# A change to a kernel

A Trainium2 kernel in raw Bass. Each change is traced through the code before it is run; then its result is given, and at the end why.

## The inputs

From the reference program:

~~~python
kernel_name = 'mk_xattn_ffn_d4_seqx_r8_d59ff1'
~~~

The reference program's inputs, by name, type and shape:

~~~text
x: float32 [4, 256, 128]
ctx_1024: float32 [4, 64, 128]
fside_SxS2_0: float32 [256, 64]
mask_BxS_bf1: bool [4, 256]
L0_xattn_Wq: float32 [128, 128]
L0_xattn_Wk: float32 [128, 128]
L0_xattn_Wv: float32 [128, 128]
L0_xattn_Wo: float32 [128, 128]
L0_ffn_Wr: float32 [128, 8]
L0_ffn_W1: float32 [8, 128, 512]
L0_ffn_W2: float32 [8, 512, 128]
L1_xattn_fm_w: float32 [8, 8]
L1_xattn_fm_b: float32 [8]
L1_xattn_fc_w: float32 [128, 256]
L1_xattn_fc_b: float32 [128]
L1_ffn_gate_w: float32 [16, 128]
L1_ffn_Wg: float32 [16, 512, 128]
L1_ffn_Wu: float32 [16, 512, 128]
L1_ffn_Wd: float32 [16, 128, 512]
L1_ffn_Sg: float32 [256, 128]
L1_ffn_Su: float32 [256, 128]
L1_ffn_Sd: float32 [128, 256]
L2_xattn_W_q: float32 [128, 128]
L2_xattn_W_k: float32 [128, 128]
L2_xattn_W_v: float32 [128, 128]
L2_xattn_W_o: float32 [128, 128]
L2_ffn_Wr: float32 [128, 16]
L2_ffn_Wg: float32 [16, 128, 64]
L2_ffn_Wu: float32 [16, 128, 64]
L2_ffn_Wd: float32 [16, 64, 128]
L2_ffn_Sg: float32 [128, 128]
L2_ffn_Su: float32 [128, 128]
L2_ffn_Sd: float32 [128, 128]
L3_xattn_Wq: float32 [16, 128, 64]
L3_xattn_Wk: float32 [16, 128, 64]
L3_xattn_Wv: float32 [16, 128, 64]
L3_xattn_Wo: float32 [1024, 128]
L3_ffn_router_w: float32 [8, 128]
L3_ffn_gate_w: float32 [8, 352, 128]
L3_ffn_up_w: float32 [8, 352, 128]
L3_ffn_down_w: float32 [8, 128, 352]
~~~

## The kernel

This version passes the check below. Parts that the changes do not touch are left out, as marked.

~~~python
import math
from contextlib import ExitStack
import concourse.bass as bass
from concourse import mybir
ALU = mybir.AluOpType
ACT = mybir.ActivationFunctionType
AX = mybir.AxisListType
F32 = mybir.dt.float32
BF16 = mybir.dt.bfloat16
I32 = mybir.dt.int32
U8 = mybir.dt.uint8
P = 128
D = 128
TOK = 1024
T = TOK // P
B = 4
KEYS = 64
BK = B * KEYS
H = 16
PAIRS = H // 2
HALF = TOK // 2
# ... lines 22 to 25 left out
E = [8, 16, 16, 8]
CAP = [320, 128]
CREDIT = 2
# ... lines 29 to 32 left out
F3_UNIT = 2 * F3_I + 3 * 128
BLOCKS = 15
WMAX = 3 * 512
def build(nc, x_in, ctxT, fside, qmask, aw0, aw1, fmT, fmb, fcb, aw2, aw3,
          wr0, wr1, wr2, wr3, fw0, fw1, fw2, fw3, sh1, sh2, out):
    with ExitStack() as ctx:
        def sb(name, shape, dt=F32):
            return ctx.enter_context(nc.sbuf_tensor(name, shape, dt))
        sems = {}
        def S(name):
            if name not in sems:
                sems[name] = ctx.enter_context(nc.semaphore(name.replace(" ", "_")))
            return sems[name]
        bank = [ctx.enter_context(nc.psum_tensor(f"bank{i}", [P, 512], F32)) for i in range(8)]
# ... lines 47 to 53 left out
        neghalf = sb("neghalf", [P, T])
        ident = sb("ident", [P, P])
# ... lines 56 to 65 left out
        rev = sb("rev", [P, 16])
        zero_bf = sb("zero_bf", [P, 512], BF16)
# ... lines 68 to 96 left out
        PT = sb("PT", [P, 2, 2, 512])
# ... lines 98 to 102 left out
        table_try = sb("table_try", [P, 1])
# ... lines 104 to 130 left out
        rp = sb("rp", [P, T * 16])
        rq = sb("rq", [P, T * 16])
        rk = sb("rk", [P, T * 16])
        r1 = sb("r1", [P, T * 16])
        r2 = sb("r2", [P, T * 16])
# ... lines 136 to 150 left out
        hh = PT[:, :, :, :].rearrange("p a b n -> p (a b) n")
        yT = sb("yT", [P, 2, 512])
# ... lines 153 to 157 left out
        xgr = sb("xgr", [P, 4, D + 16])
# ... lines 159 to 165 stand in the diff
        small = [v.rearrange("p (t e c) -> p t e c", t=T, e=e) for v, e in ((kblk_bf[:, 1, 0:T * 8 * 16], 8), (lg_bf[:, 0, 0:T * P], 16))]
        large = [v.rearrange("p (t e c) -> p t e c", t=T, e=e) for v, e in ((kblk_bf[:, 0, 0:T * 8 * 24], 8), (kblk_bf[:, 0, :], 16))]
        b_num = lg_bf[:, 1, :].rearrange("p (t s k e c) -> p t s k e c", t=T, s=2, k=2, e=4)
        a_num = [v.rearrange("p (t e c) -> p t e c", t=T, e=16) for v in (kblk_bf[:, 1, 0:T * P], lg_bf[:, 1, 0:T * P])]
# ... lines 170 to 172 left out
        idx = sb("idx", [P, 16], I32)
        second = sb("second", [P, T * 8])
        tile_of = sb("tile_of", [P, T * 8])
# ... lines 176 to 180 left out
        spread0 = sb("spread0", [96, 2, 8, 16])
# ... lines 182 to 187 stand in the diff
            return xgr0[rows, b, cols] if b < 15 else xgr0_last[rows, b - 15, cols]
# ... lines 189 to 191 left out
        ysum = lg[:, :, :, :].rearrange("p j h k -> p (j h k)").rearrange("p (c t d) -> p c t d", c=2, t=T)
        ident_bf = sb("ident_bf", [P, P], BF16)
        pair_of = sb("pair_of", [48, 8, 2, 64], BF16)
        gparts = sb("gparts", [P, T, 48], BF16)
        gT3 = sb("gT3", [48, TOK], BF16)
        pair_id = kblk[0:48, 0, :].rearrange("p (u s m) -> p u s m", u=8, s=2)
        rowd = nc.dram_tensor("rows1", (TOK, D + 16), F32, kind="Internal").ap()
        rowd0 = nc.dram_tensor("rows0", (TOK, D + 8), F32, kind="Internal").ap()
        yd = nc.dram_tensor("choices0", (2 * TOK, D), F32, kind="Internal").ap()
        xd = nc.dram_tensor("residual1", (TOK, D), F32, kind="Internal").ap()
        xd_odd = nc.dram_tensor("residual1_odd", (TOK, D), F32, kind="Internal").ap()
        rowd3 = nc.dram_tensor("rows3", (TOK, 2 * D), F32, kind="Internal").ap()
        slots = Vb[:, 0:BLOCKS * 2 * D].rearrange("p (b c) -> p b c", b=BLOCKS)
        rowpad = sb("rowpad", [P, D])
        yrows = lg[:, :, :, :].rearrange("p j h k -> p (j h k)")[:, 0:BLOCKS * P].rearrange("p (b d) -> p b d", b=BLOCKS)
# ... lines 207 to 214 left out
        num3 = kblk_bf[:, 1, 0:T * 2 * BLOCKS].rearrange("p (t k b) -> p t k b", t=T, k=2)
# ... lines 216 to 221 left out
        eoff = sb("eoff", [P, BLOCKS], I32)
# ... lines 223 to 225 left out
        pos = sb("pos", [P, T], I32)
# ... lines 227 to 245 left out
        def _(sp):
# ... lines 247 to 265 left out
                sp.dma_start(unit_view(layer, slot), fw[layer][u]).then_inc(S(f"w_in{slot}"), 16)
# ... lines 267 to 279 stand in the diff
            sp.dma_start(rowd0_t[:, :, D:D + 8], rq[:, 0:NP[0]].rearrange("p (t e) -> p t e", t=T)).then_inc(S("rows_in"), 16)
# ... lines 281 to 285 left out
                load_weights(1, u, u)
# ... lines 287 to 298 stand in the diff
            sp.dma_start(rowd_t[:, :, D:D + 16], rq[:, :].rearrange("p (t e) -> p t e", t=T)).then_inc(S("rows_in"), 16)
            sp.wait_ge(S("x_shared"), 2)
            sp.dma_start(xd_t, x[:, :, :]).then_inc(S("x_stored"), 16)
# ... lines 302 to 306 left out
            for u in range(2):
# ... lines 308 to 314 stand in the diff
                sp.dma_start(ysum[:, 0, half, :], xd_odd_t[:, half, :]).then_inc(S(landed), 16)
            sp.wait_ge(S("attn_done"), 3)
            for e in range(5, 8):
                sp.dma_start(w3[:, e * F3_UNIT:(e + 1) * F3_UNIT], fw3[e]).then_inc(S("w3_in"), 16)
            for u in range(2, 8):
                sp.wait_ge(S("down2"), done_value(2, u - 2))
                load_weights(2, u, u % 2)
# ... lines 322 to 328 stand in the diff
            sp.dma_start(rowd3_t[:, :, 0:D], xn[:, :, :]).then_inc(S("rows_in"), 16)
            sp.wait_ge(S("out_done"), 16 * BLOCKS)
        @block.gpsimd
        def _(pool):
            step = [0]
            def chain(ins):
                ins.then_inc(S("pool_step"), 1)
                step[0] += 1
                pool.wait_ge(S("pool_step"), step[0])
            chain(pool.memset(neghalf[:, :], -0.5))
            chain(pool.memset(ident[:, :], 0.0))
            chain(pool.affine_select(out=ident[:, :], in_=ident[:, :], compare_op=ALU.not_equal, fill=1.0,
                                     base=0, pattern=[[-1, P]], channel_multiplier=1))
            chain(pool.memset(hm8[:, :], 1.0))
            chain(pool.affine_select(out=hm8[:, :], in_=hm8[:, :], compare_op=ALU.is_ge, fill=0.0,
                                     base=0, pattern=[[-8, 16]], channel_multiplier=1))
            pool.affine_select(out=hm8[:, :], in_=hm8[:, :], compare_op=ALU.is_ge, fill=0.0,
                               base=7, pattern=[[8, 16]], channel_multiplier=-1).then_inc(S("const"), 1)
            pool.wait_ge(S("const"), 1)
            def later_constants():
                pool.memset(rowpad[:, :], 0.0).then_inc(S("rowpad"), 1)
# ... lines 350 to 356 stand in the diff
                chain(pool.iota(blk_row[:, :], pattern=[[1, BLOCKS]], base=0, channel_multiplier=0, allow_small_or_imprecise_dtypes=True))
                chain(pool.memset(ones_row[:, :], 1.0))
                chain(pool.memset(zero_bf[:, :], 0.0))
                chain(pool.memset(ones_bf[:, :], 1.0))
                chain(pool.affine_select(out=tri_bf[:, :], in_=ones_bf[:, :], compare_op=ALU.is_ge, fill=0.0,
                                         base=0, pattern=[[1, P]], channel_multiplier=-1))
# ... lines 363 to 371 left out
                for m, nd in ((hm16, 16), (hm64, 64)):
                    nh = P // nd
                    chain(pool.memset(m[:, :], 1.0))
                    chain(pool.affine_select(out=m[:, :], in_=m[:, :], compare_op=ALU.is_ge, fill=0.0,
                                             base=0, pattern=[[-nd, nh]], channel_multiplier=1))
                    chain(pool.affine_select(out=m[:, :], in_=m[:, :], compare_op=ALU.is_ge, fill=0.0,
                                             base=nd - 1, pattern=[[nd, nh]], channel_multiplier=-1))
# ... lines 379 to 489 left out
        def _(pe):
# ... lines 491 to 581 left out
            def attention(layer):
# ... lines 583 to 637 left out
                for t in range(-2, T + 1):
# ... lines 639 to 653 left out
                        values(G0 + t - back, (t - back) % 2, (t - back) // 2)
# ... lines 655 to 661 stand in the diff
                pe.wait_ge(S("less"), 1)
# ... lines 663 to 824 left out
            def search(layer):
# ... lines 826 to 841 left out
                keep_busy(10, 0)
            def keep_busy(n, free):
                for _ in range(n):
                    pe.matmul(bank[free][:, :], zero_bf[:, 0:P], zero_bf[:, :], start=True, stop=True)
# ... lines 846 to 874 stand in the diff
# ... lines 875 to 895 left out
                def up(s):
                    e, m = divmod(s, 4)
                    if m == 0:
                        pe.wait_ge(S(f"w_in{e % 4}"), 16 * (e // 4 + 1))
                        pe.wait_ge(S("x_Tc"), e + 1)
                    if s >= 2:
                        pe.wait_ge(S("x_h"), s - 1)
                    cols = slice((e % 2) * CAP[0], (e % 2 + 1) * CAP[0])
                    pe.matmul(bank[s % 2][:, 0:CAP[0]], wring[:, e % 4, m * P:(m + 1) * P], xgT0[:, (e // 2) % 2, cols],
                              start=True, stop=True).then_inc(S("x_up"), 1)
                def down(s):
                    e, m = divmod(s, 4)
                    pe.wait_ge(S("x_h"), s + 1)
                    if m == 0 and e >= 2:
                        pe.wait_ge(S("yT0"), e - 1)
                    pe.matmul(bank[6 + e % 2][:, 0:CAP[0]], wring[:, e % 4, 512 + m * P:512 + (m + 1) * P], hh[:, s % 4, 0:CAP[0]],
                              start=(m == 0), stop=(m == 3)).then_inc(S("x_down"), 1)
# ... lines 913 to 935 left out
            def experts2():
                open_sums()
                def up(q, wg, wu, u):
                    r, cols = q % 2, slice((q % 2) * 512, (q % 2 + 1) * 512)
                    pe.wait_ge(S("h2"), q + (CREDIT - 1))
                    pe.matmul(bank[2 * r][:, :], wg, xnT[:, cols], start=True, stop=True)
                    if u is not None:
                        pe.matmul(bank[4 + r][:, :], pair_of[:, u, :, :].rearrange("p s m -> p (s m)"), gT3[:, cols],
                                  start=True, stop=True)
                    pe.matmul(bank[2 * r + 1][:, :], wu, xnT[:, cols], start=True, stop=True).then_inc(S("gu2"), 1)
                def down(q, wd):
                    pe.wait_ge(S("h2"), q + (CREDIT + 1))
                    pe.matmul(bank[6 + q % 2][:, :], wd, hh[:, q % 2, :], start=False, stop=False,
                              skip_group_check=True).then_inc(S("down2"), 1)
# ... lines 950 to 960 left out
                for q in range(2, 18):
# ... lines 962 to 965 left out
# ... lines 966 to 978 stand in the diff
                    mm = pe.matmul(bank[4][:, 0:2 * BLOCKS], in_block[:, t, :], num3[:, t].rearrange("p k b -> p (k b)"),
# ... lines 980 to 987 stand in the diff
# ... lines 988 to 990 left out
                    pe.transpose(bank[b % 2][:, 0:P], slots[:, b, 0:P], ident[:, :]).then_inc(S("x_T"), 1)
                def up(b):
                    pe.wait_ge(S("x_Tc"), 24 + b + 1)
                    if b >= 2:
                        pe.wait_ge(S("x_sg"), 16 + b - 1)
                    pe.matmul(bank[2 + b % 2][:, 0:F3_I], x3T[:, b % 2, :], w3[:, bass.ds(base[b], F3_I)], start=True, stop=True)
                    if b >= 2:
                        pe.wait_ge(S("x_h"), 48 + b - 1)
                    pe.matmul(bank[4 + b % 2][:, 0:F3_I], x3T[:, b % 2, :], w3[:, bass.ds(base[b] + F3_I, F3_I)],
                              start=True, stop=True).then_inc(S("x_up"), 1)
# ... lines 1001 to 1007 left out
                def down(b):
                    pe.wait_ge(S("x_hTc"), 16 + b + 1)
                    if b:
                        pe.wait_ge(S("eo"), 36 + b)
                    for m in range(3):
                        mm = pe.matmul(bank[7][:, 0:D], hT3[:, b % 2, m * P:(m + 1) * P],
                                       w3[:, bass.ds(base[b] + (2 * F3_I + m * P), D)], start=(m == 0), stop=(m == 2))
                    mm.then_inc(S("x_down"), 1)
# ... lines 1016 to 1025 left out
            def shared1():
                def up(s, which):
                    m, n = s % 2, s // 2
                    if s >= 2:
                        pe.wait_ge(S("sg1") if which == 0 else S("h1"), s - 1)
                    mm = pe.matmul(bank[2 * m + which][:, :], sh1_sb[:, 2 * which + m, :], xnT[:, n * 512:(n + 1) * 512], start=True, stop=True)
                    if which == 1:
                        mm.then_inc(S("gu1"), 1)
                def down(t):
                    pe.wait_ge(S("h1"), 2 * (t // 4) + 2)
                    for m in range(2):
                        mm = pe.matmul(bank[6 + t // 4][:, (t % 4) * P:(t % 4 + 1) * P],
                                       hh[:, 2 * (t // 4) + m, (t % 4) * P:(t % 4 + 1) * P], sh1_sb[:, 4 + m, :],
                                       start=(m == 0), stop=(m == 1), skip_group_check=True)
                    if t % 4 == 3:
                        mm.then_inc(S("down1"), 1)
                return up, down
# ... lines 1043 to 1058 stand in the diff
                    return v[:, t].rearrange("p e c -> p (e c)")
                pe.wait_ge(S("large"), 2)
                pe.wait_ge(S("a_p"), 1)
# ... lines 1062 to 1068 stand in the diff
                pe.matmul(bank[4][:, 0:16], spread[:, :, :].rearrange("p a b -> p (a b)"), hm8[:, :], start=True, stop=True
                          ).then_inc(S("idx_mm"), 1)
                keep_busy(8, 0)
                def turn_in(e):
                    pe.wait_ge(S(f"gathered{e % 4}"), 16 * (3 - e % 2) + 16 * (e // 4 + 1))
                    pe.wait_ge(S("x_Tc"), 8 + e)
                    pe.transpose(bank[4][:, 0:P], xgr[:, e % 4, 0:D], ident[:, :]).then_inc(S("x_T"), 1)
# ... lines 1076 to 1103 left out
                for e in range(16):
                    turn_hidden(e)
                    if e + 1 < 16:
                        up_x(e + 1)
# ... lines 1108 to 1126 stand in the diff
                    if layer == 1:
# ... lines 1128 to 1132 left out
                    elif layer == 1:
                        experts1()
                    elif layer == 2:
# ... lines 1136 to 1144 stand in the diff
                return act.activation(dst, src, ACT.Copy)
# ... lines 1146 to 1150 left out
            def values0():
# ... lines 1152 to 1154 left out
                src = bank[3][:, :].rearrange("p (b c s n) -> p b c s n", b=B, c=PAIRS, s=2)
                for s in range(2):
                    copy(v[64 * s:64 * s + 64, :, :, s, 0:ND[0]], src[64 * s:64 * s + 64, :, :, s, :]).then_inc(S("v_sb"), 1)
            def prep(layer):
                nd = ND[layer]
                if layer == 2:
                    act.wait_ge(S("attn_done"), 2)
                    act.wait_ge(S("proj"), 11 + 1)
                    for r in range(2):
                        for s in range(2):
                            act.activation(kb2[:, :, r, s, :], bank[0][:, 0:BK].rearrange("p (b k) -> p b k", b=B), ACT.Copy,
                                           scale=hm4[:, 2 * r + s:2 * r + s + 1]).then_inc(S("projT"), 1)
# ... lines 1167 to 1172 left out
                    for r in range(2):
                        for half in range(2):
                            rows, c0 = slice(64 * half, 64 * half + 64), 16 * r + 8 * half
                            copy(vb2[rows, :, :, r, c0:c0 + 8], src[rows, :, :, r, half, :]).then_inc(S("v2"), 1)
# ... lines 1177 to 1278 left out
            def attention2():
# ... lines 1280 to 1286 left out
                for b in range(B):
                    if b >= 2:
                        act.wait_ge(S("o2_mm"), 4 + b - 1)
                    for i in range(4):
                        act.wait_ge(S("s2_mm"), 16 + 4 * b + i + 1)
                        act.activation(pe2[b % 2][:, i, :], bank[i][:, :], ACT.Exp, scale=SCALE[2]).then_inc(S("exp2"), 1)
                    if b + 2 < B:
                        query(b + 2)
            def normed(layer):
# ... lines 1296 to 1298 left out
                if layer < 3:
                    act.wait_ge(S("r_shift"), layer + 1)
                    act.activation(rl[:, 0:NP[layer]], rp[:, 0:NP[layer]], ACT.Exp).then_inc(S("r_exp"), 1)
            def gated(layer, func, q, s, k):
                act.wait_ge(S(f"h{layer}"), q + (CREDIT - 1))
                act.wait_ge(S(f"gu{layer}"), q + 1)
                act.activation(sg[0:k, s % 2, :], bank[2 * (s % 2)][0:k, :], func).then_inc(S(f"sg{layer}"), 1)
# ... lines 1306 to 1312 stand in the diff
                    if p >= 2:
# ... lines 1314 to 1317 left out
                for s in range(32):
# ... lines 1319 to 1324 left out
                    if s >= 4:
# ... lines 1326 to 1331 stand in the diff
                        act.wait_ge(S("h1"), s - 1)
                    act.activation(sg[:, s % 2, :], bank[2 * (s % 2)][:, :], ACT.Gelu).then_inc(S("sg1"), 1)
# ... lines 1334 to 1340 stand in the diff
                        act.wait_ge(S("x_up"), 32 + e - 1)
                    copy(xgT[:, e % 2, :], bank[4][:, 0:P]).then_inc(S("x_Tc"), 1)
                def gelu(e):
# ... lines 1344 to 1346 left out
                    act.activation(sg[:, e % 2, :], bank[e % 2][:, :], ACT.Gelu).then_inc(S("x_sg"), 1)
                def turned_hidden(e):
# ... lines 1349 to 1351 left out
                    copy(hh[:, 2 + e % 2, :], bank[5 + e % 2][:, :]).then_inc(S("x_hTc"), 1)
# ... lines 1353 to 1361 left out
            def experts2():
# ... lines 1363 to 1368 stand in the diff
                        act.wait_ge(S("x_up"), 48 + b - 1)
                    copy(x3T[:, b % 2, :], bank[b % 2][:, 0:P]).then_inc(S("x_Tc"), 1)
                def silu(b):
# ... lines 1372 to 1374 left out
                    act.activation(sg[:, b % 2, 0:F3_I], bank[2 + b % 2][:, 0:F3_I], ACT.Silu).then_inc(S("x_sg"), 1)
# ... lines 1376 to 1383 left out
                for b in range(BLOCKS):
                    turned_hidden(b)
                    if b + 1 < BLOCKS:
                        silu(b + 1)
                    if b + 2 < BLOCKS:
# ... lines 1389 to 1396 stand in the diff
            act.dma_start(ctx_sb[:, :], ctxT).then_inc(S("aw0_in"), 16)
            act.dma_start(aw0_sb[:, :, :], aw0).then_inc(S("aw0_in"), 16)
            act.wait_ge(S("const"), 1)
# ... lines 1400 to 1413 left out
        def _(dve):
            step = [0]
            def chain(ins):
                ins.then_inc(S("dve_step"), 1)
                step[0] += 1
                dve.wait_ge(S("dve_step"), step[0])
# ... lines 1420 to 1451 left out
                dve.tensor_scalar(sgn_i[:, :], chan_i[:, :], 3, 1, ALU.logical_shift_right, ALU.bitwise_and).then_inc(S("dve_step"), 1)
                dve.tensor_scalar(chan_i[:, :], chan_i[:, :], 15, None, ALU.bitwise_and).then_inc(S("dve_step"), 1)
# ... lines 1454 to 1661 left out
            def ev(t, layer):
                return t[:, 0:NP[layer]].rearrange("p (t e) -> p t e", t=T)
            def onehot_of_max(layer, src, dst):
                e = E[layer]
# ... lines 1666 to 1671 stand in the diff
                n, e = NP[layer], E[layer]
# ... lines 1673 to 1676 left out
                    setup()
# ... lines 1678 to 1690 stand in the diff
                    prob = ev(rq if layer == 1 else rp, layer)
                    chain(dve.tensor_tensor(prob, ev(rl, layer), rm[:, :].unsqueeze(2).broadcast_to([P, T, e]), ALU.mult))
# ... lines 1693 to 1703 stand in the diff
                if layer < 2:
# ... lines 1705 to 1711 left out
            def index_lists(layer):
# ... lines 1713 to 1717 left out
                def one_hots(dst, digit, c):
                    return dve.tensor_tensor(dst, digit.unsqueeze(3).broadcast_to([P, T, e, c]),
                                             num_i[:, 0:c].unsqueeze(1).unsqueeze(1).broadcast_to([P, T, e, c]), ALU.is_equal)
# ... lines 1721 to 1728 stand in the diff
                                                ev(tile_of, 0)[:, :, 4 * g:4 * g + 4].unsqueeze(3).broadcast_to([P, T, 4, 16]), ALU.mult)
                    ins.then_inc(S("num_t"), 1)
# ... lines 1731 to 1736 left out
                    dve.wait_ge(S("idx_mm"), 1)
# ... lines 1738 to 1749 stand in the diff
                                        hm8[:, :].unsqueeze(2).broadcast_to([P, 16, 16]), ALU.mult))
# ... lines 1751 to 1754 left out
                dve.tensor_scalar(idx[:, :], bank[4][:, 0:16], -1.0, None, ALU.add).then_inc(S("idx"), 1)
            def places():
                n = NP[3]
                dve.tensor_copy(oh_bf[:, :], rq[:, 0:n]).then_inc(S("chosen"), 1)
# ... lines 1759 to 1770 left out
                chain(dve.tensor_copy(pos[:, :], posf[:, :]))
                dve.tensor_scalar(slot_lo[:, :], pos[:, :], P - 1, None, ALU.bitwise_and)
                chain(dve.tensor_scalar(slot_hi[:, :], pos[:, :], 7, None, ALU.logical_shift_right))
# ... lines 1774 to 1780 stand in the diff
                    dve.tensor_tensor(in_block[:, tiles, :], of_slot[:, tiles].unsqueeze(2).broadcast_to([P, 4, P]),
                                      iota_row[:, :].unsqueeze(1).broadcast_to([P, 4, P]), ALU.is_equal).then_inc(S("num_t"), 1)
                mb = more[:, :].rearrange("p (b e) -> p b e", e=8)
                chain(dve.tensor_tensor(mb, upto[:, :].unsqueeze(1).broadcast_to([P, BLOCKS, 8]),
                                        blk_row[:, :].unsqueeze(2).broadcast_to([P, BLOCKS, 8]), ALU.is_le))
# ... lines 1786 to 1796 stand in the diff
                chain(dve.tensor_tensor(rest, src, parts[0], ALU.subtract))
                chain(dve.tensor_copy(parts[1], rest))
# ... lines 1799 to 1810 stand in the diff
            def search(layer):
                n, e = NP[layer], E[layer]
                cap = float(CAP[layer])
                gates = ev(rq, layer)
                chain(dve.memset(best[:, 0, 0:e, 0:1], 0.0))
                for i in range(DIGITS):
# ... lines 1817 to 1819 left out
                    dve.tensor_tensor(ind[:, :, 0:7 * e].rearrange("p t (e k) -> p t e k", k=7),
                                      gates.unsqueeze(3).broadcast_to([P, T, e, 7]),
                                      cand[:, 0:e, 1:8].bitcast(F32).unsqueeze(1).broadcast_to([P, T, e, 7]),
                                      ALU.is_ge).then_inc(S("compared"), 1)
# ... lines 1824 to 1831 left out
                dve.tensor_tensor(ev(tied, layer), gates, thr, ALU.is_equal).then_inc(S("tied"), 1)
# ... lines 1833 to 1837 left out
                if layer == 0:
                    chain(dve.tensor_tensor(fits[:, 0:n], fits[:, 0:n], above[:, 0:n], ALU.add))
                    dve.tensor_tensor(taken[:, 0:n], fits[:, 0:n], r1[:, 0:n], ALU.mult).then_inc(S("taken"), 1)
# ... lines 1841 to 1854 left out
            def gated_product(q):
# ... lines 1856 to 1858 left out
                dve.tensor_tensor(hh[:, 2 + r, :], bank[4 + r][:, :], sg[:, r, :], ALU.mult).then_inc(S("hg"), 1)
                dve.wait_ge(S("hg"), q - 1)
                dve.tensor_tensor(hh[:, r, :], bank[2 * r + 1][:, :], hh[:, 2 + r, :], ALU.mult).then_inc(S("h2"), 1)
            def experts0():
                def gate(k, p, rows, e, src, last=True):
                    dst = eo0[rows, 5 * (p % 2) + k, :]
                    ins = dve.tensor_scalar(dst, src[rows, :], gathered0(rows, 5 * p + k, slice(D + e, D + e + 1)), None, ALU.mult)
                    if last:
                        ins.then_inc(S("eo"), 1)
# ... lines 1868 to 1884 left out
                    gate(4, p, slice(0, P), e, bank[5][:, 2 * P:3 * P])
# ... lines 1886 to 1892 stand in the diff
            def experts1():
# ... lines 1894 to 1899 left out
                def finish(e):
                    dve.wait_ge(S("x_down"), 32 + e + 1)
# ... lines 1902 to 1907 stand in the diff
# ... lines 1908 to 1931 left out
            def add_out(layer):
                for c in range(2):
                    dve.wait_ge(S("f_out"), c + 1)
                    ins = dve.tensor_tensor(x[:, 4 * c:4 * c + 4, :], bank[c][:, :].rearrange("p (t d) -> p t d", t=4),
                                            x[:, 4 * c:4 * c + 4, :], ALU.add)
                    chain(ins)
                    half_stats(c)
# ... lines 1939 to 2026 left out
~~~

## The check

Each version is built for the chip and then run in the instruction-level simulator with its race detector on. The run must end, and the outputs must be finite and agree with the reference within bounds. A version can fail by a data race, a semaphore race, a deadlock, NaN or inf, wrong values, a read of memory that it has not written, or a refusal by the build. The simulator fills memory that was never written with NaN and refuses most reads of bytes that still belong to an earlier tile.

## Change 1, to the kernel above

~~~diff
--- before.py
+++ after.py
@@ -159,7 +159,10 @@
         sl_i = sb("sl_i", [P, 3, P], I32)
         num_i = sb("num_i", [P, 24], I32)
         tok_p1 = sb("tok_p1", [P, 1])
-        tile128 = sb("tile128", [P, T])
+        tok8 = sb("tok8", [P, 1])
+        tok16 = sb("tok16", [P, 1])
+        tile_no = sb("tile_no", [P, T])
+        tile_p1 = sb("tile_p1", [P, T])
         row8 = sb("row8", [P, 8])
         lg_bf = lg[:, :, :, :].bitcast(BF16).rearrange("p j h k -> p j (h k)")
         kblk_bf = kblk[:, :, :].bitcast(BF16)
@@ -182,6 +185,7 @@
         empty = sb("empty", [P, 20])
         to_row = sb("to_row", [P, 20], I32)
         from_row = sb("from_row", [P, 20], I32)
+        row_lo = sb("row_lo", [P, 20], I32)
         xgr0 = A_flat[:, 0:15 * (D + 8)].rearrange("p (b c) -> p b c", b=15)
         xgr0_last = kblk[:, 1, 0:5 * (D + 8)].rearrange("p (b c) -> p b c", b=5)
         def gathered0(rows, b, cols):
@@ -267,13 +271,13 @@
             for u in range(3):
                 load_weights(0, u, u)
             sp.wait_ge(S("rowpad"), 1)
-            sp.dma_start(yd.rearrange("(b p) d -> p b d", p=P), rowpad[:, :].unsqueeze(1).broadcast_to([P, 2 * T, D])
+            sp.dma_start(yd.rearrange("(p b) d -> p b d", p=P), rowpad[:, :].unsqueeze(1).broadcast_to([P, 2 * T, D])
                          ).then_inc(S("padded"), 16)
-            sp.dma_start(xd_odd.rearrange("(b p) d -> p b d", p=P), rowpad[:, :].unsqueeze(1).broadcast_to([P, T, D])
+            sp.dma_start(xd_odd.rearrange("(p b) d -> p b d", p=P), rowpad[:, :].unsqueeze(1).broadcast_to([P, T, D])
                          ).then_inc(S("padded"), 16)
             sp.wait_ge(S("attn_done"), 1)
             load_weights(0, 3, 3)
-            rowd0_t = rowd0.rearrange("(t p) c -> p t c", p=P)
+            rowd0_t = rowd0.rearrange("(p t) c -> p t c", t=T)
             sp.wait_ge(S("f_xn"), T)
             sp.dma_start(rowd0_t[:, :, 0:D], xn[:, :, :]).then_inc(S("rows_in"), 16)
             sp.wait_ge(S("probs"), 1)
@@ -287,12 +291,10 @@
             for p in range(2):
                 sp.wait_ge(S(f"sent{p}"), 2 * 5 * 16)
             for h in range(2):
-                for c in range(2):
-                    sp.dma_start(ysum[:, c, 4 * h:4 * h + 4, :],
-                                 yd[c * TOK + h * HALF:c * TOK + (h + 1) * HALF, :].rearrange("(t p) d -> p t d", p=P)
-                                 ).then_inc(S(f"y_in{h}"), 16)
-            rowd_t = rowd.rearrange("(t p) c -> p t c", p=P)
-            xd_t = xd.rearrange("(t p) d -> p t d", p=P)
+                sp.dma_start(ysum[:, :, 4 * h:4 * h + 4, :], yd.rearrange("(p c t) d -> p c t d", c=2, t=T)[:, :, 4 * h:4 * h + 4, :]
+                             ).then_inc(S(f"y_in{h}"), 16)
+            rowd_t = rowd.rearrange("(p t) c -> p t c", p=P)
+            xd_t = xd.rearrange("(p t) d -> p t d", p=P)
             sp.wait_ge(S("f_xn"), 2 * T)
             sp.dma_start(rowd_t[:, :, 0:D], xn[:, :, :]).then_inc(S("rows_in"), 16)
             sp.wait_ge(S("probs"), 2)
@@ -308,7 +310,7 @@
                 load_weights(2, u, u)
             for p in range(2):
                 sp.wait_ge(S(f"sent{p}"), 160 + 8 * 16)
-            xd_odd_t = xd_odd.rearrange("(t p) d -> p t d", p=P)
+            xd_odd_t = xd_odd.rearrange("(p t) d -> p t d", p=P)
             for h, landed in enumerate(("x_in", "x_back")):
                 half = slice(4 * h, 4 * h + 4)
                 sp.dma_start(x[:, half, :], xd_t[:, half, :]).then_inc(S(landed), 16)
@@ -322,7 +324,7 @@
             sp.wait_ge(S("down2"), done_value(2, 7))
             for e in range(5):
                 sp.dma_start(w3[:, e * F3_UNIT:(e + 1) * F3_UNIT], fw3[e]).then_inc(S("w3_in"), 16)
-            rowd3_t = rowd3.rearrange("(t p) c -> p t c", p=P)
+            rowd3_t = rowd3.rearrange("(p t) c -> p t c", p=P)
             sp.wait_ge(S("attn_done"), 4)
             sp.dma_start(rowd3_t[:, :, D:2 * D], x[:, :, :]).then_inc(S("rows_in"), 16)
             sp.wait_ge(S("f_xn"), 4 * T)
@@ -350,7 +352,10 @@
                 chain(pool.memset(zrow8[:, :], 0.0))
                 chain(pool.iota(num_i[:, :], pattern=[[1, 24]], base=0, channel_multiplier=0))
                 chain(pool.iota(tok_p1[:, :], pattern=[[1, 1]], base=1, channel_multiplier=1, allow_small_or_imprecise_dtypes=True))
-                chain(pool.iota(tile128[:, :], pattern=[[P, T]], base=0, channel_multiplier=0, allow_small_or_imprecise_dtypes=True))
+                chain(pool.iota(tok8[:, :], pattern=[[1, 1]], base=0, channel_multiplier=T, allow_small_or_imprecise_dtypes=True))
+                chain(pool.iota(tok16[:, :], pattern=[[1, 1]], base=0, channel_multiplier=2 * T, allow_small_or_imprecise_dtypes=True))
+                chain(pool.iota(tile_no[:, :], pattern=[[1, T]], base=0, channel_multiplier=0, allow_small_or_imprecise_dtypes=True))
+                chain(pool.iota(tile_p1[:, :], pattern=[[1, T]], base=1, channel_multiplier=0, allow_small_or_imprecise_dtypes=True))
                 chain(pool.iota(odd64[:, :].rearrange("p (q r) -> p q r", r=2), pattern=[[0, 4], [64, 2]], base=0, channel_multiplier=0,
                                 allow_small_or_imprecise_dtypes=True))
                 chain(pool.iota(k128[:, :], pattern=[[P, 8]], base=0, channel_multiplier=0, allow_small_or_imprecise_dtypes=True))
@@ -655,7 +660,7 @@
                     if layer != 3 and t >= 1:
                         project(G0 + t - 1, (t - 1) % 2)
             def attention1():
-                pe.wait_ge(S("y_in1"), 32)
+                pe.wait_ge(S("y_in1"), 16)
                 keep_busy(11, 7)
                 pe.wait_ge(S("projT"), 8)
                 pe.wait_ge(S("v_sb"), 2 + 8)
@@ -846,29 +851,6 @@
             def open_sums():
                 for c in range(2):
                     pe.matmul(bank[6 + c][:, :], zero_bf[:, 0:P], zero_bf[:, :], start=True, stop=False, skip_group_check=True)
-            def add_out(layer):
-                pe.wait_ge(S("f_yT"), 2)
-                for t in range(T):
-                    mm = pe.transpose(bank[t // 4][:, (t % 4) * P:(t % 4 + 1) * P],
-                                      yT[:, t // 4, (t % 4) * P:(t % 4 + 1) * P], ident[:, :])
-                    if t % 4 == 3:
-                        mm.then_inc(S("f_out"), 1)
-            def gated_steps(layer, steps, q0, wg, wu, wd, src, flag):
-                ns = len(steps)
-                def up(s):
-                    m, n, k = steps[s]
-                    r = s % 2
-                    pe.wait_ge(S(f"h{layer}"), q0 + (s + CREDIT - 1))
-                    pe.matmul(bank[2 * r][0:k, :], wg(m), src[:, n * 512:(n + 1) * 512], start=True, stop=True)
-                    pe.matmul(bank[2 * r + 1][0:k, :], wu(m), src[:, n * 512:(n + 1) * 512],
-                              start=True, stop=True).then_inc(S(f"gu{layer}"), 1)
-                def down(s):
-                    m, n, k = steps[s]
-                    pe.wait_ge(S(f"h{layer}"), q0 + (s + CREDIT + 1))
-                    mm = pe.matmul(bank[6 + n][:, :], wd(m)[0:k, :], hh[0:k, s % 2, :], start=False, stop=flag and s >= ns - 1,
-                                   skip_group_check=True)
-                    mm.then_inc(S(f"down{layer}"), 1)
-                return up, down
             def experts0():
                 pe.wait_ge(S("large"), 1)
                 pe.wait_ge(S("b_p"), 1)
@@ -966,13 +948,27 @@
                     up(q, w[:, 0:P], w[:, P:2 * P], u)
                     if q > 2:
                         down(q - 1, wring[:, ((q - 3) // 2) % 2, 2 * P:3 * P])
+                close_sum(0)
+                turn_sums(0)
                 down(17, wring[:, 1, 2 * P:3 * P])
+                close_sum(1)
+                turn_sums(1)
+            def close_sum(c):
+                pe.matmul(bank[6 + c][:, :], zero_bf[:, 0:P], zero_bf[:, :], start=False, stop=True, skip_group_check=True
+                          ).then_inc(S("f_sum"), 1)
+            def turn_sums(c):
+                pe.wait_ge(S("f_yT"), c + 1)
+                for t in range(4 * c, 4 * c + 4):
+                    mm = pe.transpose(bank[c][:, (t % 4) * P:(t % 4 + 1) * P],
+                                      yT[:, c, (t % 4) * P:(t % 4 + 1) * P], ident[:, :])
+                mm.then_inc(S("f_out"), 1)
             def experts3():
                 n = NP[3]
                 pe.wait_ge(S("chosen"), 1)
                 for t in range(T):
                     pe.matmul(bank[4][:, 0:8], ones_bf[:, :], oh_bf[:, t * 8:(t + 1) * 8], start=(t == 0), stop=(t == T - 1))
                 ranks(oh_bf, n, 8).then_inc(S("places"), 1)
+                keep_busy(8, 6)
                 for t in range(T):
                     if t % 4 == 0:
                         pe.wait_ge(S("num_t"), 2 + t // 4 + 1)
@@ -980,8 +976,10 @@
                                    start=(t == 0), stop=(t == T - 1))
                 mm.then_inc(S("tok_mm"), 1)
                 pe.wait_ge(S("block_experts"), 1)
-                base = [pe.value_load(eoff[0:1, h:h + 1], min_val=0, max_val=7 * F3_UNIT) for h in range(BLOCKS)]
+                _, base = nc.values_load_multi_w_load_instructions(eoff[0:1, 0:BLOCKS], engines=(mybir.EngineType.PE,),
+                                                                   min_val=0, max_val=7 * F3_UNIT)
                 pe.wait_ge(S("w3_in"), 16 * 8)
+                pe.wait_ge(S("pos"), 1)
                 keep_busy(8, 6)
                 def turn_in(b):
                     k = b % 8
@@ -1043,16 +1041,15 @@
             def shared1_first():
                 up, down = shared1()
                 pe.wait_ge(S("sh_in"), 32)
-                for s in range(2):
-                    up(s, 0)
-                    up(s, 1)
+                up(0, 0)
+                up(0, 1)
             def shared1_beside(i):
                 up, down = shared1()
-                if i < 4:
-                    up(2 + i // 2, i % 2)
-                elif i < 8:
-                    down(2 * i - 8)
-                    down(2 * i - 7)
+                if i < 6:
+                    up(1 + i // 2, i % 2)
+                else:
+                    down(2 * i - 12)
+                    down(2 * i - 11)
             def experts1():
                 out = bank[5][:, 0:256]
                 def ab(v, t):
@@ -1062,7 +1059,7 @@
                 for t in range(T):
                     pe.matmul(out, ab(a_num[0], t), ab(large[1], t), start=(t == 0), stop=False)
                 pe.wait_ge(S("num_t"), 2)
-                for t in range(1, T):
+                for t in range(T):
                     mm = pe.matmul(out, ab(a_num[1], t), ab(large[1], t), start=False, stop=(t == T - 1))
                 mm.then_inc(S("tok_mm"), 1)
                 pe.wait_ge(S("spread"), 2)
@@ -1108,19 +1105,15 @@
                     if e + 2 < 16:
                         turn_in(e + 2)
                     down_x(e)
-            def close_sums(layer):
-                for c in range(2):
-                    mm = pe.matmul(bank[6 + c][:, :], zero_bf[:, 0:P], zero_bf[:, :], start=False, stop=True, skip_group_check=True)
-                    mm.then_inc(S("f_sum"), 1)
             pe.wait_ge(S("const"), 1)
             for layer in range(4):
                 if layer in attn_layers:
                     prep(layer)
                     attention2() if layer == 2 else attention1() if layer == 1 else attention(layer)
                 if layer in route_layers():
+                    pe.wait_ge(S("const"), 2)
+                    keep_busy(8, 3)
                     pe.wait_ge(S("banks_free_a"), layer + 1)
-                    pe.wait_ge(S("const"), 2)
-                    keep_busy(5, 3)
                     normed(layer)
                     if layer == 0:
                         values3_first()
@@ -1136,9 +1129,6 @@
                         experts2()
                     else:
                         experts3()
-                    if layer == 2:
-                        close_sums(2)
-                        add_out(2)
         @block.scalar
         def _(act):
             def copy(dst, src):
@@ -1306,7 +1296,7 @@
             def experts0():
                 act.wait_ge(S("small"), 1)
                 for g in range(2):
-                    ins = act.activation(b_num[:, :, g, 0], small[0][:, :, 4 * g:4 * g + 4, :], ACT.Copy, scale=tok_p1[:, 0:1])
+                    ins = act.activation(b_num[:, :, g, 0], small[0][:, :, 4 * g:4 * g + 4, :], ACT.Copy, scale=tok16[:, 0:1])
                 ins.then_inc(S("b_p"), 1)
                 def turned_in(p, i):
                     act.wait_ge(S("x_T"), 2 * p + i + 1)
@@ -1326,6 +1316,7 @@
                         act.wait_ge(S("x_down"), s - 3)
                     act.activation(hh[:, s % 4, 0:CAP[0]], bank[s % 2][:, 0:CAP[0]], ACT.Relu).then_inc(S("x_h"), 1)
             def experts1():
+                act.activation(table_try[:, :], neghalf[:, 0:1], ACT.Gelu)
                 def gelu1(s):
                     act.wait_ge(S("gu1"), s + 1)
                     if s >= 2:
@@ -1334,7 +1325,7 @@
                 for s in range(4):
                     gelu1(s)
                 act.wait_ge(S("small"), 2)
-                act.activation(a_num[0], small[1], ACT.Copy, scale=tok_p1[:, 0:1]).then_inc(S("a_p"), 1)
+                act.activation(a_num[0], small[1], ACT.Copy, scale=tok8[:, 0:1]).then_inc(S("a_p"), 1)
                 def turned_in(e):
                     act.wait_ge(S("x_T"), 8 + e + 1)
                     if e >= 2:
@@ -1363,6 +1354,7 @@
                 for s in range(18):
                     gated(2, ACT.Silu, s, s, P)
             def experts3():
+                act.activation(table_try[:, :], neghalf[:, 0:1], ACT.Silu)
                 def turned_in(b):
                     act.wait_ge(S("x_T"), 24 + b + 1)
                     if b >= 2:
@@ -1389,8 +1381,9 @@
                         turned_in(b + 2)
             def add_out(layer):
                 for c in range(2):
-                    act.wait_ge(S("f_sum"), 2)
+                    act.wait_ge(S("f_sum"), c + 1)
                     copy(yT[:, c, :], bank[6 + c][:, :]).then_inc(S("f_yT"), 1)
+                act.activation(table_try[:, :], neghalf[:, 0:1], ACT.Exp)
             for name, n in (("at_s", 2), ("at_pt", 4), ("at_o", 2), ("at_y", 2), ("at_z", 0)):
                 if n:
                     act.sem_inc(S(name), n)
@@ -1666,6 +1659,9 @@
                 chain(dve.tensor_reduce(rm[:, :], src, AX.X, ALU.max))
                 chain(dve.tensor_tensor(ev(rk, layer), src, rm[:, :].unsqueeze(2).broadcast_to([P, T, e]), ALU.is_equal))
                 chain(dve.tensor_tensor(ev(rk, layer), ev(rk, layer), rev[:, 0:e].unsqueeze(1).broadcast_to([P, T, e]), ALU.mult))
+                first_of_marked(layer, dst)
+            def first_of_marked(layer, dst):
+                e = E[layer]
                 chain(dve.tensor_reduce(rm[:, :], ev(rk, layer), AX.X, ALU.max))
                 chain(dve.tensor_tensor(dst, ev(rk, layer), rm[:, :].unsqueeze(2).broadcast_to([P, T, e]), ALU.is_equal))
             def route(layer):
@@ -1678,13 +1674,21 @@
                 dve.wait_ge(S("router"), layer + 1)
                 z = bank[5 if layer < 3 else 2][:, 0:n].rearrange("p (t e) -> p t e", t=T)
                 if layer == 3:
-                    chain(dve.tensor_copy(ev(rp, 3), z))
-                    onehot_of_max(3, ev(rp, 3), ev(rq, 3))
+                    onehot_of_max(3, z, ev(rq, 3))
                     places()
                     return
                 else:
                     chain(dve.tensor_reduce(rm[:, :], z, AX.X, ALU.max))
                     dve.tensor_tensor(ev(rp, layer), z, rm[:, :].unsqueeze(2).broadcast_to([P, T, e]), ALU.subtract).then_inc(S("r_shift"), 1)
+                    if layer != 1:
+                        dve.wait_ge(S("r_shift"), layer + 1)
+                        best2 = ev(second if layer == 0 else rq, layer)
+                        chain(dve.scalar_tensor_tensor(out=ev(rk, layer), in0=ev(rp, layer), scalar=0.0,
+                                                       in1=rev[:, 0:e].unsqueeze(1).broadcast_to([P, T, e]), op0=ALU.is_ge, op1=ALU.mult))
+                        first_of_marked(layer, ev(r1, layer))
+                        chain(dve.scalar_tensor_tensor(out=r2[:, 0:n], in0=r1[:, 0:n], scalar=-1e30, in1=rp[:, 0:n], op0=ALU.mult, op1=ALU.add))
+                        onehot_of_max(layer, ev(r2, layer), best2)
+                        chain(dve.tensor_tensor(ev(r1, layer), ev(r1, layer), best2, ALU.add))
                     dve.wait_ge(S("r_exp"), layer + 1)
                     chain(dve.tensor_reduce(rr[:, :], ev(rl, layer), AX.X, ALU.add))
                     chain(dve.reciprocal(rm[:, :], rr[:, :]))
@@ -1693,11 +1697,6 @@
                     if layer == 1:
                         dve.sem_inc(S("probs"), 1)
                     else:
-                        onehot_of_max(layer, prob, ev(r1, layer))
-                        chain(dve.scalar_tensor_tensor(out=r2[:, 0:n], in0=r1[:, 0:n], scalar=-4.0, in1=rp[:, 0:n], op0=ALU.mult, op1=ALU.add))
-                        best2 = ev(second if layer == 0 else rq, layer)
-                        onehot_of_max(layer, ev(r2, layer), best2)
-                        chain(dve.tensor_tensor(ev(r1, layer), ev(r1, layer), best2, ALU.add))
                         chain(dve.tensor_tensor(rq[:, 0:n], r1[:, 0:n], rp[:, 0:n], ALU.mult))
                         if layer == 0:
                             dve.sem_inc(S("probs"), 1)
@@ -1721,8 +1720,8 @@
                 if layer == 0:
                     one_hots(small[0], lo, 16).then_inc(S("small"), 1)
                     one_hots(large[0], hi, 24).then_inc(S("large"), 1)
-                    chain(dve.scalar_tensor_tensor(out=ev(tile_of, 0), in0=ev(second, 0), scalar=float(TOK),
-                                                   in1=tile128[:, :].unsqueeze(2).broadcast_to([P, T, 8]), op0=ALU.mult, op1=ALU.add))
+                    chain(dve.scalar_tensor_tensor(out=ev(tile_of, 0), in0=ev(second, 0), scalar=float(T),
+                                                   in1=tile_p1[:, :].unsqueeze(2).broadcast_to([P, T, 8]), op0=ALU.mult, op1=ALU.add))
                     dve.wait_ge(S("small"), 1)
                     for g in range(2):
                         ins = dve.tensor_tensor(b_num[:, :, g, 1], small[0][:, :, 4 * g:4 * g + 4, :],
@@ -1738,12 +1737,14 @@
                     chain(dve.tensor_scalar(empty[:, :], bank[4][:, 0:20], 0.0, float(1 << 20), ALU.is_equal, ALU.mult))
                     chain(dve.scalar_tensor_tensor(out=to_row[:, :], in0=bank[4][:, 0:20], scalar=-1.0, in1=empty[:, :],
                                                    op0=ALU.add, op1=ALU.add))
-                    dve.tensor_scalar(from_row[:, :], to_row[:, :], TOK - 1, None, ALU.bitwise_and).then_inc(S("idx"), 1)
+                    dve.tensor_scalar(from_row[:, :], to_row[:, :], 2 * T * (P - 1), 1, ALU.bitwise_and, ALU.logical_shift_right)
+                    chain(dve.tensor_scalar(row_lo[:, :], to_row[:, :], T - 1, None, ALU.bitwise_and))
+                    dve.tensor_tensor(from_row[:, :], from_row[:, :], row_lo[:, :], ALU.bitwise_or).then_inc(S("idx"), 1)
                     return
                 one_hots(small[1], hi, 8).then_inc(S("small"), 1)
                 one_hots(large[1], lo, 16).then_inc(S("large"), 1)
                 dve.wait_ge(S("small"), 2)
-                dve.tensor_tensor(a_num[1], small[1], tile128[:, :].unsqueeze(2).unsqueeze(3).broadcast_to([P, T, 16, 8]), ALU.mult
+                dve.tensor_tensor(a_num[1], small[1], tile_p1[:, :].unsqueeze(2).unsqueeze(3).broadcast_to([P, T, 16, 8]), ALU.mult
                                   ).then_inc(S("num_t"), 1)
                 dve.wait_ge(S("tok_mm"), 2)
                 chain(dve.tensor_tensor(own[:, :, :], bank[5][:, 0:256].rearrange("p (e b) -> p e b", e=16),
@@ -1774,7 +1775,7 @@
                 dve.tensor_copy(of_slot[:, :], slot_lo[:, :])
                 chain(dve.tensor_tensor(num3[:, :, 0], slot_hi[:, :].unsqueeze(2).broadcast_to([P, T, BLOCKS]),
                                         num_i[:, 0:BLOCKS].unsqueeze(1).broadcast_to([P, T, BLOCKS]), ALU.is_equal))
-                chain(dve.tensor_tensor(num3[:, :, 1], num3[:, :, 0], tile128[:, :].unsqueeze(2).broadcast_to([P, T, BLOCKS]), ALU.mult))
+                chain(dve.tensor_tensor(num3[:, :, 1], num3[:, :, 0], tile_no[:, :].unsqueeze(2).broadcast_to([P, T, BLOCKS]), ALU.mult))
                 chain(dve.tensor_scalar(num3[:, :, 0], num3[:, :, 0], tok_p1[:, 0:1], None, ALU.mult))
                 for h in range(2):
                     tiles = slice(4 * h, 4 * h + 4)
@@ -1786,11 +1787,13 @@
                 chain(dve.tensor_reduce(ebf[:, :], mb, AX.X, ALU.add))
                 dve.tensor_scalar(eoff[:, :], ebf[:, :], 7.0, float(F3_UNIT), ALU.min, ALU.mult).then_inc(S("block_experts"), 1)
                 dve.wait_ge(S("tok_mm"), 3)
-                chain(dve.tensor_copy(empty[:, 0:BLOCKS], bank[4][:, 0:BLOCKS]))
-                chain(dve.scalar_tensor_tensor(out=to_row[:, 0:BLOCKS], in0=bank[4][:, BLOCKS:2 * BLOCKS], scalar=-1.0,
-                                               in1=empty[:, 0:BLOCKS], op0=ALU.add, op1=ALU.add))
+                tok, tile = bank[4][:, 0:BLOCKS], bank[4][:, BLOCKS:2 * BLOCKS]
+                chain(dve.tensor_scalar(empty[:, 0:BLOCKS], tok, -1.0, float(T), ALU.add, ALU.mult))
+                chain(dve.tensor_tensor(to_row[:, 0:BLOCKS], tile, empty[:, 0:BLOCKS], ALU.add))
                 dve.tensor_scalar(from_row[:, 0:BLOCKS], to_row[:, 0:BLOCKS], TOK - 1, None, ALU.bitwise_and).then_inc(S("idx"), 1)
-                chain(dve.tensor_scalar(empty[:, 0:BLOCKS], empty[:, 0:BLOCKS], 0.0, float(1 << 20), ALU.is_equal, ALU.mult))
+                chain(dve.tensor_scalar(empty[:, 0:BLOCKS], tile, float(P), -1.0, ALU.mult, ALU.add))
+                chain(dve.tensor_tensor(empty[:, 0:BLOCKS], tok, empty[:, 0:BLOCKS], ALU.add))
+                chain(dve.tensor_scalar(to_row[:, 0:BLOCKS], tok, 0.0, float(1 << 20), ALU.is_equal, ALU.mult))
                 dve.tensor_tensor(to_row[:, 0:BLOCKS], to_row[:, 0:BLOCKS], empty[:, 0:BLOCKS], ALU.add).then_inc(S("pos"), 1)
             def split(src, rest, parts):
                 chain(dve.tensor_copy(parts[0], src))
@@ -1799,12 +1802,14 @@
                 chain(dve.tensor_tensor(rest, rest, parts[1], ALU.subtract))
                 chain(dve.tensor_copy(parts[2], rest))
             def shared1_beside(i):
-                if i in (0, 1, 4, 5):
-                    s = i if i < 2 else i - 2
+                if i % 2:
+                    s = i // 2
+                    if s == 4:
+                        return
                     dve.wait_ge(S("sg1"), s + 1)
                     dve.tensor_tensor(hh[:, s, :], bank[2 * (s % 2) + 1][:, :], sg[:, s % 2, :], ALU.mult).then_inc(S("h1"), 1)
-                elif i >= 8:
-                    c = i - 8
+            def add_shared1():
+                for c in range(2):
                     dve.wait_ge(S("down1"), c + 1)
                     dve.tensor_tensor(x[:, 4 * c:4 * c + 4, :], bank[6 + c][:, :].rearrange("p (t d) -> p t d", t=4),
                                       x[:, 4 * c:4 * c + 4, :], ALU.add).then_inc(S("x_shared"), 1)
@@ -1886,7 +1891,7 @@
                 dve.wait_ge(S("eo"), 20)
             def add_choices():
                 for h in range(2):
-                    dve.wait_ge(S(f"y_in{h}"), 32)
+                    dve.wait_ge(S(f"y_in{h}"), 16)
                     for c in range(2):
                         chain(dve.tensor_tensor(x[:, 4 * h:4 * h + 4, :], ysum[:, c, 4 * h:4 * h + 4, :], x[:, 4 * h:4 * h + 4, :], ALU.add))
                     half_stats(h)
@@ -1902,6 +1907,7 @@
                     if e >= 3:
                         dve.wait_ge(S(f"sent{(e - 3) % 2}"), 160 + 16 * ((e - 3) // 2 + 1))
                     dve.tensor_copy(eo[:, e % 3, :], bank[7][:, 0:D]).then_inc(S("eo"), 1)
+                add_shared1()
                 hidden(0)
                 for e in range(16):
                     if e + 1 < 16:
~~~

### Trace

1. The diff, hunk by hunk:
 - Constants: `tile128` becomes `tok8`, `tok16`, `tile_no`, `tile_p1`; `row_lo` is new.
 - DRAM views `yd`, `xd_odd`, `rowd0`, `rowd`, `xd`, `rowd3` become partition-major. The `ysum` load is one DMA per half, so `y_in{h}` waits drop from 32 to 16.
 - PE: layer-2 sums close one by one (banks 6, 7, then 0, 1). In `experts3`: extra `keep_busy(8, 6)`, a multi-load of `base`, a `pos` wait. `shared1` work is redistributed. `keep_busy(8, 3)` moves ahead of `banks_free_a`.
 - ACT: scales `tok16`/`tok8`, three `table_try` activations, per-half `f_sum` wait.
 - DVE: top-2 from shifted logits, new index arithmetic, `add_shared1` moved into `experts1`.

2. Layer 0 numbers. `b_num[..., 0]` is one-hot times 16p, and `b_num[..., 1]` is one-hot times `second*8 + t + 1`. Both are exact in BF16: 127·16 is a 7-bit number shifted, and the other is at most 16. The sum minus 1 is 16p+8c+t. The read view is `"(p c t) d -> p c t d"`, whose row is 16p+8c+t, so the two match. An empty slot gives 0, then -1+2^20, still out of range for the scatter.

3. `from_row` is `(to_row & 2032) >> 1`, which is 8p, OR'ed with `to_row & 7`, which is t. `rowd0` is `"(p t) c"`, row 8p+t, a match. For p=127, c=1, t=7: to_row=2047, 1016|7=1023. An empty slot, 1048575, also gives 1023, in bounds. Is `from_row` read stale by the OR? Its writer has no increment, but `chain` on `row_lo` follows it and is waited on. The Trainium skill's VectorE page gives strict FIFO with a pipeline flush, and says one intervening DVE op or the semaphore removes the stale read; here both stand. All operands are I32.

4. Layer 1. `a_num[0]` is 8p and `a_num[1]` is t+1. The second PE loop must now include t=0, since its term is 1; the diff has `for t in range(T)`. The sum minus 1 is 8p+t, matching `rowd`, `xd` and `xd_odd`. The first loop keeps `start=(t == 0)` and the second `start=False`.

5. Layer 3. `tok` is p+1 and `tile` is t. `empty=(tok-1)*8` and `to_row=8p+t`, so `from_row` reads partition-major `rowd3`. Then `empty = 128t-1+tok = 128t+p`, the original output row, and `to_row` is rebuilt as flag·2^20 plus it. An empty slot gives from_row = -8 & 1023 = 1016, in bounds, and to_row = 2^20-1. Each instruction has one PSUM input.

6. Can PE overwrite bank 4 while DVE still reads `tok` and `tile` after `idx`? `up(0)` writes bank 4 in `experts3`. The added `pe.wait_ge(S("pos"), 1)` is met only by the last instruction of `places`, after every bank 4 read. DVE needs only `tok_mm` 3, issued earlier, so there is no cycle. `to_row` is rewritten after `from_row` read it, on the same FIFO with chained operations between.

7. DMA counts. Each half of `ysum` is one transfer of [128, 2, 4, 128] with the partition in dim 0. It adds 16 to `y_in{h}`, and both printed waiters ask for 16. The zero fills cover every row of `yd` and `xd_odd`.

8. Shared expert, PE against DVE. PE before search: up(0). i=0,1: up(1). i=2,3: up(2), needing sg1≥1 then h1≥1. i=4,5: up(3), needing sg1≥2 and h1≥2. i=6..9: down(0)..down(7), with h1≥4 at i=8. DVE makes h1 number 1 at i=1, 2 at i=3, 3 at i=5 and 4 at i=7; i=9 returns. DVE i=3 needs gu1≥2 from PE i=1; i=5 needs PE i=3; i=7 needs PE i=5. No cycle. The unguarded `else` needs ten digits. The old DVE branch indexed up to 9 with `c = i - 8`, and the new `s == 4` return fits i=9; the constant's line is left out.

9. `add_shared1` reads banks 6 and 7 later than before. Who writes them next? The PE hidden transposes use banks 5 and 6 (`bank[5 + e % 2]`), and `down_x` uses bank 7, read by `finish`. The hidden transposes depend on `hidden(e)`, which DVE runs after `add_shared1`; `down_x(0)` follows `turn_hidden(0)` in PE order. ACT writes `hh` slots 2 and 3 only from those transposes, after `down1` 2. SP waits `x_shared` 2 after its first layer-1 weight loads, so this moves the store without a cycle.

10. Layer 2 end. After q=17, down(16) has been issued, so bank 6 has all even q. `close_sum(0)` gives f_sum 1; ACT copies after its 18 gates, whose last needs h2≥18. The transposes write bank 0, last read by ACT's gate 16, before the copy. down(17) writes bank 7, then f_sum 2. Bank 1 was read by DVE's product 16, and down(17) waited h2≥20. `f_out` rises to 1 and 2, as DVE's `add_out` asks. The closures are defined before they are called.

11. Routing. `r_shift` reaches 1, 2, 3 in layers 0 to 2, so waiting layer+1 is exact. `rp` is read by ACT and DVE together, and overwritten by `prob` only after `r_exp`. The mark `rp >= 0` is true at the maximum, where the difference is 0. `-1e30` masks the first choice and stays finite. In layer 3, z is one PSUM operand beside SBUF `rm`. Near-ties could choose differently from softmax values, which is likely a negligible effect.

12. `table_try` activations read `neghalf`, written before `const` 1, which ACT waits on. All writers printed are ACT. `tok8` and `tok16` lie before the end of the later constants, where `tok_p1` lay.

13. `keep_busy(8, 3)` now precedes `banks_free_a`. Can bank 3 still be in use? In layer 2 ACT's `exp2` reads bank 3 as scores, and PE's output products consume those exponentials. The bank map of the layer 0, 1 and 3 attention tails is left out, as is what raises `banks_free_a`. No printed line shows an open read of bank 3. `const` 2, which covers `zero_bf`, is still awaited first. The same holds for the early `keep_busy(8, 6)` in `experts3`: the bank of `ranks` is left out, while bank 6's layer-2 sum was copied before f_yT 1.

14. `values_load_multi_w_load_instructions` reads `eoff[0:1, 0:BLOCKS]` after `block_experts`. Its builder behaviour is not printed; the bounds and engine are plausible. The sizes of the SBUF tensors grow by 120 bytes per partition.

15. Weighing: the row layouts agree on both sides, and every changed count matches its waiters. The riskiest new access is DVE's late read of bank 4, closed by `pe.wait_ge(S("pos"), 1)`. The residual risk is a bank race from the two early `keep_busy` calls, on unprinted lines. The forecast is a pass.

Verdict before the run: it passes the check (chance of passing: 80 in 100).

### Result

The version passed the check.

## Why change 1 passed

A near version failed with a data race:

~~~text
PsumBankConflict: PSUM bank conflict (core 0): PE WRITE(bank4) and the earlier DVE READ(bank4) both use PSUM bank 4, partitions 0-31, and nothing orders them: the earlier instruction is DVE instruction #748 and engine PE is only synchronized with DVE instructions through #745.
Prior Instruction I-6249 : DVE TensorScalarPtr wait:S[dve_step]>=303 out=[dt.int32@to_row_set:[[20, 128], [1, 15]]] in=[dt.float32@bank4_set:[[512, 128], [1, 15]], 0, 1048576] op0=AluOpType.is_equal reverse0=False op1=AluOpType.mult reverse1=False apply_transpose=False is_tensor_scalar_addr=False is_scalar_tensor_tensor=False is_tensor_tensor_scan=False negate_second_output=False  update:S[dve_step]++1
[cut]
~~~

From that version to this one (the hunks that bear on the fault; 4 others are left out):

~~~diff
--- before.py
+++ after.py
@@ -979,4 +980,5 @@
                                                                    min_val=0, max_val=7 * F3_UNIT)
                 pe.wait_ge(S("w3_in"), 16 * 8)
+                pe.wait_ge(S("pos"), 1)
                 keep_busy(8, 6)
                 def turn_in(b):
~~~

The place most easily broken is bank 4 in layer 3. After `from_row` raises `idx`, `places()` still reads `tile` once and `tok` twice from bank 4, the last read making `to_row` with `tok, 0.0, float(1 << 20)`. In the kernel before the change, the printed operations after `idx` used only `empty` and `to_row`, so ordering through `idx` covered the bank 4 reads.

PE's `up(b)` writes `bank[4 + b % 2]`, so `up(0)` writes bank 4. The added `pe.wait_ge(S("pos"), 1)` stands before those writes. `pos` is raised by the final DVE instruction, behind the chained reads.

The near version lacked that wait. Its message shows PE ordered only through DVE #745 while #748 reads bank 4 with `is_equal` and 1048576. Counting back from that instruction, #745 is the `from_row` operation carrying `idx`. The message does not name the PE instruction; it is likely the layer-3 `up(0)` write.

The deciding rule is the PSUM page's and the message's: two engines on one bank and quadrant must be ordered, whichever columns they touch. The code supplies the order.

The trace in hindsight. The forecast was right. Step 6 decided it: it named `up(0)` against the DVE reads after `idx`, and closed them with the `pos` wait, which matches the near version's missing order. No step's conclusion is false, but step 3 misplaces one source: strict FIFO for VectorE is stated on the PSUM page, not on the VectorE page. The VectorE page does name the intervening operation that step 3 relies on. Recounts hold: 1023 and 1016 for empty slots' source rows, `h2` at 18 and 20, 120 bytes of growth in tensor sizes. Steps 8, 13 and 14 rested on left-out lines or unseen builder behaviour, and step 11 guessed that near-ties are negligible. The pass settles those doubts for the simulator and this input only: bank 3 and bank 6 under the early `keep_busy`, the ten calls of the shared work, and the multi-load. Chip behaviour was not run.

To carry over. When a change adds PSUM reads after the semaphore that used to mark the last one, find the next access to that bank by each other engine, read or write, and check that it is ordered behind the new last read, for example by a wait for an increment on that read or on a later compute instruction of its engine.
